# A change to a kernel

A Trainium2 kernel in Tile. Each change is traced through the code before it is run; then its result is given, and at the end why.

## The inputs

The reference program's inputs, by name, type and shape:

~~~text
x: float32 [1, 4096, 512]
ctx_1024: float32 [1, 3202, 512]
itok_BxS2_4_31999: int32 [1, 3202]
ctxb_2048x64: float32 [1, 3202, 64]
L0_xattn_A: float32 [64, 64]
L0_xattn_Bmat: float32 [512, 64]
L0_xattn_Cmat: float32 [64, 512]
L0_xattn_W_in: float32 [512, 512]
L0_xattn_b_in: float32 [512]
L0_xattn_W_qkv: float32 [1536, 512]
L0_xattn_b_qkv: float32 [1536]
L0_xattn_W_o: float32 [512, 512]
L0_xattn_b_o: float32 [512]
L0_xattn_W_prog: float32 [512, 64]
L0_xattn_b_prog: float32 [512]
L0_xattn_g1: float32 [512]
L0_xattn_beta1: float32 [512]
L0_xattn_g2: float32 [512]
L0_xattn_beta2: float32 [512]
~~~

## The kernel

This version passes the check below. Parts that the changes do not touch are left out, as marked.

~~~python
from contextlib import ExitStack
import concourse.bass as bass
import concourse.tile as tile
from concourse import mybir
from concourse.masks import make_identity
from concourse._compat import with_exitstack
F32 = mybir.dt.float32
BF16 = mybir.dt.bfloat16
I32 = mybir.dt.int32
AF = mybir.ActivationFunctionType
ALU = mybir.AluOpType
AX = mybir.AxisListType
PSUM = bass.MemoryType.PSUM
DRAM = bass.MemoryType.DRAM
T, S2, H, NH, HD, NS = 4096, 3202, 512, 8, 64, 64
P = 128
NC = H // P
NCH = 26
CK = 124
NDC = NCH // 2
GC = 4
QB = 512
NQB = T // QB
NT = QB // P
QU = QB // 2
LAG = 3
EPS = 1e-5
L = 16
WARM = 8
NCK = T // L // 2
TOL = 2.0**-21
def keys(c):
    return CK if c < GC else CK - 1
def key0(c):
    return c * (CK - 1) + min(c, GC)
# ... lines 36 to 58 left out
):
    nc = tc.nc
    dram = ctx.enter_context(tc.tile_pool(name="dram", bufs=1, space=DRAM))
    x1d = dram.tile([T, H], F32, name="x1d")
    kd = dram.tile([NC, NDC, P, 2 * CK], F32, name="kd")
    vd = dram.tile([NC, NDC, CK, 2, P], F32, name="vd")
    const = ctx.enter_context(tc.tile_pool(name="const", bufs=1))
    u = const.tile([P, L, NCK], F32, name="u")
    ident = const.tile([P, P], F32, name="ident")
    make_identity(nc, ident)
    ones = const.tile([P, HD], F32, name="ones")
    nc.vector.memset(ones, 1.0)
    neg_half = const.tile([P, 1], F32, name="neg_half")
    nc.gpsimd.memset(neg_half, -0.5)
    g1s = const.tile([P, NC], F32, name="g1s")
    be1s = const.tile([P, NC], F32, name="be1s")
    g2s = const.tile([P, NC], F32, name="g2s")
    be2s = const.tile([P, NC], F32, name="be2s")
    bqkv = const.tile([P, 3 * NC], F32, name="bqkv")
    wc = const.tile([P, NC, NS], F32, name="wc")
    bu = const.tile([P, 1], F32, name="bu")
    rowb = const.tile([P, H], F32, name="rowb")
    modb = const.tile([P, H], F32, name="modb")
    a_t = const.tile([P, P], F32, name="a_t")
    nc.vector.memset(a_t, 0.0)
    actx = ctx.enter_context(ExitStack())
    kv = actx.enter_context(tc.tile_pool(name="kv", bufs=1))
    wq = kv.tile([P, NC, H], F32, name="wq")
    wo = kv.tile([P, NC, H], F32, name="wo")
    ln = actx.enter_context(tc.tile_pool(name="ln", bufs=2))
    def normalize(xt, n, name, later=False, pool=None):
        pool = pool or ln
        st = pool.tile([P, nc.vector.BN_STATS_DIM], F32, tag="st", name=f"st_{name}")
        nc.vector.bn_stats(st[:n], xt[:n])
        mv = pool.tile([P, nc.vector.BN_AGGR_DIM], F32, tag="mv", name=f"mv_{name}")
        nc.vector.bn_aggr(mv[:n], st[:n])
        ve = pool.tile([P, 1], F32, tag="ve", name=f"ve_{name}")
        nc.gpsimd.tensor_scalar(ve[:n], mv[:n, 1:2], EPS, None, ALU.add)
        rstd = pool.tile([P, 1], F32, tag="rstd", name=f"rstd_{name}")
        nc.gpsimd.tensor_tensor(rstd[:n], ve[:n], neg_half[:n], ALU.pow)
        nmr = pool.tile([P, 1], F32, tag="nmr", name=f"nmr_{name}")
        nc.gpsimd.tensor_scalar(
            nmr[:n], mv[:n, 0:1], rstd[:n], -1.0, ALU.mult, ALU.mult
        )
        def scaled():
            xh = pool.tile([P, H], F32, tag="xh", name=f"xh_{name}")
            nc.scalar.activation(
                xh[:n], xt[:n], AF.Identity, bias=nmr[:n], scale=rstd[:n]
            )
            return xh
        return scaled if later else scaled()
    def transposes(pool, tag, xh, n, name):
        tp = pool.tile([P, NC, P], F32, tag=tag, name=f"tp_{name}")
        for c in range(NC):
            nc.tensor.transpose(
                tp[:, c, :n], xh[:n, c * P : (c + 1) * P], ident[:n, :n]
            )
        return tp[:, :, :n]
    xp_ = actx.enter_context(tc.tile_pool(name="xp", bufs=2))
    xnp = actx.enter_context(tc.tile_pool(name="xnp", bufs=2))
    qp = actx.enter_context(tc.tile_pool(name="qp", bufs=6))
    ps_m = actx.enter_context(tc.tile_pool(name="ps_m", bufs=2, space=PSUM))
    qt = {}
    def queries(Q, fetched=None):
        xns = []
        for half in range(2):
            xn = xnp.tile([P, NC, QU], F32, tag="xn", name=f"xn_{Q}_{half}")
            xns.append(xn)
            for t in range(NT // 2):
                r = Q * QB + half * QU + t * P
                if fetched:
                    xt = fetched[:, half * (NT // 2) + t, :]
                else:
                    xt = xp_.tile([P, H], F32, tag="x", name=f"x_{r}", bufs=3)
                    nc.sync.dma_start(xt, x[r : r + P, :])
                    yield False
                scaled = normalize(xt, P, f"x{r}", later=True)
                yield False
                yield False
                xh = scaled()
                yield False
                tp = transposes(ps_m, "m", xh, P, f"x{r}")
                yield True
                nc.scalar.copy(xn[:, :, t * P : (t + 1) * P], tp)
                yield False
                yield False
        for hp in range(NC):
            pq = ps_m.tile([P, 512], F32, tag="m", name=f"pq_{Q}_{hp}")
            for half in range(2):
                for i in range(NC):
                    nc.tensor.matmul(
                        pq[:, half * QU : (half + 1) * QU],
                        wq[:, i, hp * P : (hp + 1) * P],
                        xns[half][:, i, :],
                        start=(i == 0),
                        stop=(i == NC - 1),
                    )
            yield True
            t = qp.tile([P, QB], F32, tag="q", name=f"q_{Q}_{hp}")
            nc.scalar.activation(
                t, pq, AF.Identity, bias=bias[:, hp : hp + 1], scale=HD**-0.5
            )
            qt[Q, hp] = t
            yield False
    prep = ExitStack()
    kps = prep.enter_context(tc.tile_pool(name="kps", bufs=2, space=PSUM))
    wp = prep.enter_context(tc.tile_pool(name="wkv", bufs=1))
    cin = prep.enter_context(tc.tile_pool(name="cin", bufs=3))
    ctp = prep.enter_context(tc.tile_pool(name="cT", bufs=2))
    wsrc = wqkv_t.rearrange("(c p) o -> p c o", p=P)
    bias = const.tile([P, 3 * NC], F32, name="bias")
    wk = wp.tile([P, NC, H], F32, name="wk")
    wv = wp.tile([P, NC, H], F32, name="wv")
    raw = [wp.tile([P, NC, H], F32, name=f"raw_{k}") for k in "qkv"]
    def fetch_w(k, queue, part=slice(0, NC)):
        queue.dma_start(raw[k][:, part], wsrc[:, part, k * H : (k + 1) * H])
    def gain(k, w):
        for i in range(NC):
            nc.vector.tensor_scalar(
                w[:, i, :], raw[k][:, i, :], g1s[:, i : i + 1], None, ALU.mult
            )
    def shift(k):
        pr = ps_m.tile([P, 512], F32, tag="m", name=f"pr_{k}")
        for i in range(NC):
            nc.tensor.matmul(
                pr[0:1, :], be1s[:, i : i + 1], raw[k][:, i, :],
                start=(i == 0), stop=(i == NC - 1),
            )
        yield
        row = wp.tile([1, H], F32, name=f"shift_{k}")
        nc.vector.tensor_copy(row, pr[0:1, :])
        yield
        pb = ps_m.tile([P, 512], F32, tag="m", name=f"pb_{k}")
        for o in range(NC):
            nc.tensor.matmul(
                pb[:, o : o + 1], row[:, o * P : (o + 1) * P], ones[0:1, 0:1],
                start=True, stop=True,
            )
        yield
        nc.vector.tensor_tensor(
            bias[:, k * NC : (k + 1) * NC],
            pb[:, :NC],
            bqkv[:, k * NC : (k + 1) * NC],
            ALU.add,
        )
        yield
    def side():
        fetch_w(0, nc.scalar)
        yield from shift(2)
        win = wp.tile([P, NC, H], F32, name="win")
        nc.scalar.dma_start(win, w_in.rearrange("(c p) i -> p c i", p=P))
        bm = wp.tile([P, NC, NS], F32, name="bm")
        nc.scalar.dma_start(bm, bmat.rearrange("(c p) s -> p c s", p=P))
        bi = wp.tile([P, NC], F32, name="bi")
# ... lines 213 to 215 left out
        cb = wp.tile([P, S2 // P, NS], F32, name="cb")
        a = S2 // P * P
        nc.scalar.dma_start(cb, ctxb[:a, :].rearrange("(p c) d -> p c d", p=P))
        cb2 = wp.tile([S2 - a, NS], F32, name="cb2")
        nc.scalar.dma_start(cb2, ctxb[a:, :])
        x0 = wp.tile([P, NT, H], F32, name="x0")
# ... lines 222 to 225 left out
        wp_t = wp.tile([NS, H], F32, name="wp_t")
        nc.scalar.dma_start(wp_t, wprog_t)
        for k in (0, NS):
            nc.scalar.dma_start(a_t[k : k + NS, k : k + NS], at)
        yield
        nc.scalar.dma_start(wo, wo_t.rearrange("(c p) o -> p c o", p=P))
        pw = ps_m.tile([P, 512], F32, tag="m", name="pw")
        for c in range(NC):
            nc.tensor.matmul(
                pw[:NS, :], bm[:, c, :], win[:, c, :], start=(c == 0), stop=(c == NC - 1)
            )
        yield
        wct = wp.tile([NS, H], F32, name="wct")
        nc.vector.tensor_copy(wct, pw[:NS, :])
        yield
        pt = ps_m.tile([P, NC, P], F32, tag="m", name="pt")
        for i in range(NC):
            nc.tensor.transpose(
                pt[:, i, :NS], wct[:, i * P : (i + 1) * P], ident[:NS, :NS]
            )
        yield
        wcr = wp.tile([P, NC, NS], F32, name="wcr")
        nc.vector.tensor_copy(wcr, pt[:, :, :NS])
        for i in range(NC):
            nc.vector.tensor_scalar(
                wc[:, i, :], wcr[:, i, :], g2s[:, i : i + 1], None, ALU.mult
            )
        yield
        pb = ps_m.tile([P, 512], F32, tag="m", name="pb")
        for c in range(NC):
            nc.tensor.matmul(
                pb[:NS, 0:1], bm[:, c, :], bi[:, c : c + 1], start=(c == 0), stop=False
            )
        for i in range(NC):
# ... lines 260 to 265 left out
        sums = wp.tile([P, NS], F32, name="sums")
        nc.vector.tensor_reduce(sums, cb.rearrange("p c d -> p d c"), AX.X, ALU.add)
        nc.scalar.dma_start(x0, x[:QB, :].rearrange("(t p) h -> p t h", p=P))
        yield
        pm = ps_m.tile([P, 512], F32, tag="m", name="pm")
        for i, t in enumerate((sums, cb2)):
            n = t.shape[0]
            nc.tensor.matmul(
                pm[:NS, 0:1], t, ones[:n, 0:1], start=(i == 0), stop=(i == 1)
            )
        yield
        mean = wp.tile([NS, 1], F32, name="mean")
        nc.vector.tensor_scalar(mean, pm[:NS, 0:1], 1.0 / S2, None, ALU.mult)
        yield
        for dst, terms in (
            (modb, [(mean, wp_t)]),
            (rowb, [(bias[:, 2 * NC + c : 2 * NC + c + 1], wo[:, c, :]) for c in range(NC)]),
        ):
            pr = ps_m.tile([P, 512], F32, tag="m", name="pr")
            for i, (left, right) in enumerate(terms):
                nc.tensor.matmul(
                    pr, left.to_broadcast([left.shape[0], P]), right,
                    start=(i == 0), stop=(i == len(terms) - 1),
                )
# ... lines 290 to 294 left out
    def load_chunk(c):
        if c < NCH:
            n = keys(c)
            xt = cin.tile([CK, H], F32, tag="cx", name=f"cx_{c}", bufs=8)
            nc.sync.dma_start(xt[:n], ctx_in[key0(c) : key0(c) + n, :])
            cxs[c] = xt
    def norm_chunk(c):
        if c < NCH:
            xhs[c] = normalize(cxs.pop(c), keys(c), f"c{c}", pool=cin)
    def turn_chunk(c):
        if c < NCH:
            g, n = c // GC, keys(c)
            if c % GC == 0:
                cts[g] = ctp.tile([P, NC, GC * CK], F32, tag="ct", name=f"ct_{g}")
            o = key0(c) - key0(g * GC)
            copy = nc.vector.tensor_copy if c % 2 else nc.scalar.copy
            copy(cts[g][:, :, o : o + n], transposes(kps, "t", xhs.pop(c), n, f"c{c}"))
    with tc.manual_schedule():
# ... lines 313 to 331 left out
        first = shift(1)
        for c in range(NCH):
# ... lines 334 to 337 left out
            pv = kps.tile([P, 512], F32, tag="v", name=f"pv_{c}")
# ... lines 339 to 347 left out
            vs = cin.tile([CK, NC, P], F32, tag="vs", name=f"vs_{c}")
# ... lines 349 to 362 left out
            for hp in range(NC):
                pk = kps.tile([P, 512], F32, tag="k", name=f"pk_{g}_{hp}")
# ... lines 365 to 372 left out
                ks = cin.tile([P, GC * CK], F32, tag="ks", name=f"ks_{g}_{hp}")
# ... lines 374 to 385 left out
    ps_s = lctx.enter_context(tc.tile_pool(name="ps_s", bufs=2, space=PSUM))
    ps_b = lctx.enter_context(tc.tile_pool(name="ps_b", bufs=1, space=PSUM))
    ps_o = lctx.enter_context(tc.tile_pool(name="ps_o", bufs=1, space=PSUM))
    accp = actx.enter_context(tc.tile_pool(name="accp", bufs=2))
    op = actx.enter_context(tc.tile_pool(name="op", bufs=6))
    small = actx.enter_context(tc.tile_pool(name="small", bufs=2))
    kp = lctx.enter_context(tc.tile_pool(name="kp", bufs=NDC))
    sp_ = lctx.enter_context(tc.tile_pool(name="sp_", bufs=NDC + LAG + 4))
    o_t = {}
    def scores(w, c):
        n, q = keys(2 * c), w["q"]
        s = ps_s.tile([P, 2, 2, QU], F32, tag="s", name=f"s_{w['name']}_{c}")
        for b in range(2):
            for a in range(2):
                r = slice(a * HD, (a + 1) * HD)
                nc.tensor.matmul(
                    s[:n, a, b, :],
                    kts[(*w["at"][:2], c)][r, b * n : (b + 1) * n],
                    q[r],
                    start=True,
                    stop=True,
                )
        t = sp_.tile([CK, 2, 2, QU], F32, tag="s", name=f"p_{w['name']}_{c}")
        w["s"][c] = t
        w["ps"] = s
        nc.scalar.copy(t[:n], s[:n])
    def running(w, c):
        n, s = keys(2 * c), w["ps"]
        if c == 0:
            w["top"] = w["s"][0]
            return
        before = w["top"]
        if c == 1:
            w["top"] = accp.tile([CK, 2, 2, QU], F32, tag="top", name=f"top_{w['name']}")
        nc.vector.tensor_tensor(w["top"][:n], s[:n], before[:n], ALU.max)
    def maximum(w):
        m = small.tile([P, 2, 2], F32, tag="m", name=f"m_{w['name']}")
        tps = []
        for t in range(2):
            tp = ps_m.tile([P, 2, 2, CK], F32, tag="m", name=f"tt_{w['name']}_{t}")
            tps.append(tp)
            for a in range(2):
                for b in range(2):
                    nc.tensor.transpose(
                        tp[:, a, b, :],
                        w["top"][:, a, b, t * P : (t + 1) * P],
                        ident[:CK, :CK],
                    )
        yield
        for t in range(2):
            nc.vector.tensor_reduce(
                m[:, t, :], tps[t].rearrange("p a b k -> p a (b k)"), AX.X, ALU.max
            )
        yield
        mb = ps_b.tile([P, 2, QU], F32, tag="b", name=f"mb_{w['name']}")
        w["mb"] = mb
        for t in range(2):
            for a in range(2):
                nc.tensor.transpose(
                    mb[:CK, a, t * P : (t + 1) * P],
                    m[:, t, a : a + 1].to_broadcast([P, CK]),
                    ident,
                )
    def subtract(w, c):
        n, t = keys(2 * c), w["s"][c]
        nc.vector.tensor_tensor(
            t[:n],
            t[:n],
            w["mb"][:n].unsqueeze(2).to_broadcast([n, 2, 2, QU]),
            ALU.subtract,
        )
    def weights(w, c):
        n, t = keys(2 * c), w["s"][c]
        nc.scalar.activation(t[:n], t[:n], AF.Exp)
        if w["last"] and c in PE_SUMS:
            return
        before = w.get("acc")
        if before is None:
            w["acc"] = t
            return
        if c == 1:
            w["acc"] = accp.tile([CK, 2, 2, QU], F32, tag="acc", name=f"acc_{w['name']}")
        nc.gpsimd.tensor_tensor(w["acc"][:n], t[:n], before[:n], ALU.add)
    def product(w, c):
        n, t = keys(2 * c), w["s"].pop(c)
        if c == 0:
            w["po"] = ps_o.tile([P, 2, QU], F32, tag="o", name=f"po_{w['name']}")
        for b in range(2):
            for a in range(2):
                nc.tensor.matmul(
                    w["po"][a * HD : (a + 1) * HD, 0, :],
                    vts[(*w["at"][:2], c)][:n, b, a * HD : (a + 1) * HD],
                    t[:n, a, b, :],
                    start=(c == 0 and b == 0),
                    stop=(c == NDC - 1 and b == 1),
                )
        if w["last"] and c in PE_SUMS:
            if c == PE_SUMS[0]:
                w["pd"] = ps_m.tile([P, 512], F32, tag="m", name=f"pd_{w['name']}")
            sums(w["pd"], t, n, c == PE_SUMS[0], False)
    def sums(pd, t, n, start, stop):
        for b in range(2):
            for a in range(2):
                nc.tensor.matmul(
                    pd[a * HD : (a + 1) * HD, :QU],
                    ones[:n],
                    t[:n, a, b, :],
                    start=(start and b == 0),
                    stop=(stop and b == 1),
                )
    def finish_last(w):
        Q, hp, half = w["at"]
        o = o_t[Q, hp][:, half * QU : (half + 1) * QU]
        nc.scalar.copy(o, w["po"][:, 0, :])
        sums(w["pd"], w["acc"], CK, False, True)
        rd = op.tile([P, QU], F32, tag="rd", name="rd_last", bufs=1)
        for t in range(2):
            nc.vector.reciprocal(
                rd[:, t * P : (t + 1) * P], w["pd"][:, t * P : (t + 1) * P]
            )
        nc.vector.tensor_tensor(o, o, rd, ALU.mult)
    def finish(w):
        Q, hp, half = w["at"]
        name = w["name"]
        if half == 0:
            o_t[Q, hp] = op.tile([P, QB], F32, tag="o", name=f"o_{Q}_{hp}")
        o = o_t[Q, hp][:, half * QU : (half + 1) * QU]
        nc.scalar.copy(o, w["po"][:, 0, :])
        acc = w["acc"]
        both = accp.tile([CK, 2, QU], F32, tag="both", name=f"both_{name}", bufs=1)
        nc.gpsimd.tensor_tensor(both, acc[:, :, 0, :], acc[:, :, 1, :], ALU.add)
        yield False
        yield False
        pd = ps_m.tile([P, 2, 2, CK], F32, tag="m", name=f"pd_{name}")
        for t in range(2):
            for a in range(2):
                nc.tensor.transpose(
                    pd[:, t, a, :], both[:, a, t * P : (t + 1) * P], ident[:CK, :CK]
                )
        yield True
        rd = small.tile([P, 2, 2], F32, tag="rd", name=f"rd_{name}")
        nc.vector.tensor_reduce(rd, pd, AX.X, ALU.add)
        nc.vector.reciprocal(rd, rd)
        wide = op.tile([P, 2, 2, HD], F32, tag="rd", name=f"wide_{name}", bufs=1)
        nc.scalar.copy(wide, rd.unsqueeze(3).to_broadcast([P, 2, 2, HD]))
        yield False
        yield False
        rb = ps_m.tile([P, 512], F32, tag="m", name=f"rb_{name}")
        for t in range(2):
            nc.tensor.transpose(
                rb[:, t * P : (t + 1) * P],
                wide[:, t].rearrange("p a d -> p (a d)"),
                ident,
            )
        yield True
        nc.vector.tensor_tensor(o, o, rb[:, :QU], ALU.mult)
        yield False
    def project(Q, tiles=range(NT), pools=None):
        xp, n_x, n_t = pools or (xp_, 3, 1)
        for t in tiles:
            r = Q * QB + t * P
            xt = xp.tile([P, H], F32, tag="x", name=f"xr_{r}", bufs=n_x)
            nc.sync.dma_start(xt, x[r : r + P, :])
            yield False
            nc.gpsimd.tensor_tensor(xt, xt, rowb, ALU.add)
            pa = ps_m.tile([P, H], F32, tag="m", name=f"pa_{r}")
            for c in range(NC):
                nc.tensor.matmul(
                    pa,
                    o_t[Q, c][:, t * P : (t + 1) * P],
                    wo[:, c, :],
                    start=(c == 0),
                    stop=(c == NC - 1),
                )
            yield True
            x1 = xp.tile([P, H], F32, tag="x1", name=f"x1_{r}")
            nc.vector.tensor_tensor(x1, pa, xt, ALU.add)
            scaled = normalize(x1, P, f"y{r}", later=True)
            xs = x1
            if Q == NQB - 1:
                nc.gpsimd.tensor_tensor(xt, x1, modb, ALU.add)
                xs = xt
            yield False
            yield False
            yield False
            xh = scaled()
            yield False
            nc.sync.dma_start(x1d[r : r + P, :], xs)
            tp = transposes(ps_m, "m", xh, P, f"y{r}")
            yield True
            xn = xp.tile([P, NC, P], F32, tag="xn2", name=f"xn2_{r}", bufs=n_t)
            nc.scalar.copy(xn, tp)
            yield False
            yield False
            half, c0 = divmod(r // L, NCK)
            hs = slice(half * NS, (half + 1) * NS)
            pu = ps_m.tile([P, P], F32, tag="m", name=f"pu_{r}")
            for c in range(NC):
                nc.tensor.matmul(
                    pu[hs], wc[:, c, :], xn[:, c, :], start=(c == 0), stop=(c == NC - 1)
                )
            yield True
            nc.vector.tensor_scalar(
                u[hs, :, c0 : c0 + P // L].rearrange("s j c -> s c j"),
                pu[hs].rearrange("s (c j) -> s c j", j=L),
                bu[hs],
                None,
                ALU.add,
            )
            yield False
    kts, vts = {}, {}
    def load_k(i, c):
        Q, hp, half = units[i]
        if half == 0:
            t = kp.tile([P, 2 * CK], F32, tag="k", name=f"k_{Q}_{hp}_{c}")
            n = 2 * keys(2 * c)
            nc.sync.dma_start(t[:, :n], kd[hp, c, :, :n])
            kts[Q, hp, c] = t
    def load_v(i, c):
        Q, hp, half = units[i]
        if half == 0:
            t = kp.tile([CK, 2, P], F32, tag="v", name=f"v_{Q}_{hp}_{c}")
            n = keys(2 * c)
            nc.sync.dma_start(t[:n], vd[hp, c, :n])
            vts[Q, hp, c] = t
    units = [(Q, hp, half) for Q in range(NQB) for hp in range(NC) for half in range(2)]
    steps = [(i, c) for i in range(len(units)) for c in range(NDC)]
    AHEAD = 4
    PE_SUMS = range(2, NDC, 2)
    ws, first, rest = {}, [], []
    held = {}
    def at(k):
        if 0 <= k < len(steps):
            return ws[steps[k][0]], steps[k][1]
    def background(more=True):
        for k, g in enumerate((first, rest)):
            for again in range(2):
                if not g or not (more or held.get(k)):
                    break
                was = held.get(k)
                held[k] = next(g[0], None)
                if held[k] is None:
                    g.pop(0)
                    continue
                if not was:
                    break
    with tc.manual_schedule():
        for g in range(AHEAD):
            load_k(*steps[g])
        for g in range(len(steps) + NDC + LAG + 2):
# ... lines 636 to 640 left out
            if g < len(steps):
                i, c = steps[g]
                Q, hp, half = units[i]
                if c == 0:
                    ws[i] = dict(
                        name=f"{Q}_{hp}_{half}", at=units[i], s={}, last=i == len(units) - 1,
                        q=qt[Q, hp][:, half * QU : (half + 1) * QU],
                    )
                    if (hp, half) == (1, 1) and Q + 1 < NQB:
                        rest.append(queries(Q + 1))
            now, prev, sub, exp, mul = at(g), at(g - 1), at(b), at(b - 1), at(b - 2)
            ends = {k: at(g - k)[0] for k in (1, 2, 3) if at(g - k) and at(g - k)[1] == NDC - 1}
            if 3 in ends and sub:
                subtract(*sub)
            if prev:
                running(*prev)
            if exp:
                weights(*exp)
            if now:
                scores(*now)
            if 3 not in ends and sub:
                subtract(*sub)
            if 2 in ends:
                next(ends[2]["max"])
            if mul:
                product(*mul)
                if mul[0]["last"] and mul[1] == NDC - 1:
                    finish_last(mul[0])
                elif mul[1] == NDC - 1:
                    first.append(finish(mul[0]))
                    if mul[0]["at"][1:] == (NC - 1, 1):
                        rest.insert(0, project(mul[0]["at"][0]))
            if 3 in ends:
                next(ends[3]["max"], None)
            background(more=1 not in ends)
            if 1 in ends:
                ends[1]["max"] = maximum(ends[1])
                next(ends[1]["max"])
        while first or rest:
            background()
    lctx.close()
    tp_ = ctx.enter_context(tc.tile_pool(name="tp_", bufs=1))
    x1r = x1d.rearrange("(v c j) o -> v j c o", v=2, j=L)
# ... lines 684 to 686 left out
    def fetch(v, j, c0, c1, name):
        if (v, j) not in rows or c0 == 0:
            rows[v, j] = tp_.tile([P, H], F32, tag="row", name=f"row_{name}_{v}_{j}", bufs=2 * L)
        t = rows[v, j][c0:c1]
        nc.sync.dma_start(t, x1r[v, j, c0:c1])
        if c0 == 0:
            nc.gpsimd.tensor_tensor(t, t, modb[:c1], ALU.add)
    tails = [project(NQB - 1, (t,), (tp_, NT, NT)) for t in range(NT)]
    for g in tails:
        next(g)
    for j in range(L):
        fetch(0, j, 0, NCK, "c")
        fetch(1, j, 0, done, "c")
    while tails:
        for g in list(tails):
            if next(g, None) is None:
                tails.remove(g)
    for j in range(L):
        fetch(1, j, done, NCK, "c")
    sp = tp_
    c2 = sp.tile([P, H], F32, name="c2")
    for k in (0, NS):
        nc.scalar.dma_start(c2[k : k + NS], cmat)
    a_half = sp.tile([P, P], F32, name="a_half")
    nc.vector.tensor_scalar(a_half, a_t, 0.5, None, ALU.mult)
    thp = ctx.enter_context(tc.tile_pool(name="thp", bufs=2))
    ps_z = ctx.enter_context(tc.tile_pool(name="ps_z", bufs=3, space=PSUM))
    ps_y = ctx.enter_context(tc.tile_pool(name="ps_y", bufs=3, space=PSUM))
    us = sp.tile([P, NCK], F32, name="us")
# ... lines 716 to 718 left out
    he = [sp.tile([P, NCK], F32, name=f"he{i}") for i in range(2)]
    h = sp.tile([P, L, NCK], F32, name="h")
    ok = sp.tile([P, NCK], F32, name="ok")
    def move(dst, t):
        nc.vector.tensor_copy(dst[:, 1:], t[:, : NCK - 1])
        nc.vector.tensor_copy(dst[NS:, 0:1], t[:NS, NCK - 1 :])
    def sweep(first, start, name, each=None):
        banks = {}
        for j in range(first, L):
            q = j // 4
            if q not in banks:
                z = ps_z.tile([P, 4, NCK], F32, tag="z", name=f"z_{name}_{q}")
# ... lines 731 to 747 left out
            th = thp.tile([P, NCK], F32, tag="th", name=f"th_{name}_{j}")
# ... lines 749 to 752 left out
    def output(j, name):
        s = thp.tile([P, NCK], F32, tag="st", name=f"st_{name}_{j}")
        nc.vector.scalar_tensor_tensor(s, h[:, j, :], 0.5, u[:, j, :], ALU.mult, ALU.add)
        pys = []
        for v in range(2):
            r = slice(v * NS, (v + 1) * NS)
            py = ps_y.tile([P, H], F32, tag="y", name=f"py_{name}_{j}_{v}")
            pys.append(py)
            nc.tensor.matmul(py, s[r], c2[r], start=True, stop=True)
        for v, py in enumerate(pys):
# ... lines 763 to 772 left out
    top = sp.tile([P, 1], F32, name="top")
# ... lines 774 to 777 left out
    df = sp.tile([P, NCK], F32, name="df")
# ... lines 779 to 784 left out
    bad = sp.tile([P, 1], F32, name="bad")
    nc.vector.tensor_reduce(bad, ok, AX.X, ALU.add, negate=True)
    nc.vector.tensor_scalar(bad, bad, float(NCK), None, ALU.add)
    pbad = ps_y.tile([P, H], F32, tag="y", name="pbad")
    nc.tensor.matmul(pbad[0:1, 0:1], bad, ones[:, 0:1], start=True, stop=True)
    nbad = sp.tile([1, 1], I32, name="nbad")
# ... lines 791 to 801 left out
def _columns(a):
    return a.reshape(-1, P).T
_L = "L0_xattn_"
_INS = [
# ... lines 806 to 824 left out
def kernel(**inputs):
# ... lines 826 to 832 left out
    for name, lay in _INS:
# ... lines 834 to 836 left out
        args.append(
            nc.dram_tensor(
# ... lines 839 to 841 left out
    args.append(nc.dram_tensor("out_dram", (T, H), F32, kind="ExternalOutput").ap())
# ... lines 843 to 847 left out
~~~

## The check

Each version is built for the chip and then run in the instruction-level simulator with its race detector on. The run must end, and the outputs must be finite and agree with the reference within bounds. A version can fail by a data race, a semaphore race, a deadlock, NaN or inf, wrong values, a read of memory that it has not written, or a refusal by the build. The simulator fills memory that was never written with NaN and refuses most reads of bytes that still belong to an earlier tile. Tile gives a tile its slot at its first write; tiles of one tag take their slots in the order in which the code first writes them, while other ready work may be reordered; a deadlock over slots is found when the kernel is built. The race detector takes semaphore waits and drains, with what follows from them, as order. Queue order serves between TensorE's matmuls and transposes, except in the row-tile case below; on another engine it does not order a compute instruction's write after an earlier compute instruction's read, whatever the distance. It also counts as data races, when nothing orders them, two engines on one PSUM bank and 32-partition quadrant, reads included; two matmuls from different row tiles of one tiling mode into one bank and quadrant; and two Pool instructions in which different Q7 cores both read or both write the same 16 partitions, the cores being counted from each operand's start partition. A wait on an engine's compute instruction covers its earlier compute instructions. Most reads of SBUF or PSUM bytes last written under another tensor's name are refused, padding included.

## Change 1, to the kernel above

~~~diff
--- before.py
+++ after.py
@@ -85,7 +85,7 @@
     kv = actx.enter_context(tc.tile_pool(name="kv", bufs=1))
     wq = kv.tile([P, NC, H], F32, name="wq")
     wo = kv.tile([P, NC, H], F32, name="wo")
-    ln = actx.enter_context(tc.tile_pool(name="ln", bufs=2))
+    ln = actx.enter_context(tc.tile_pool(name="ln", bufs=3))
     def normalize(xt, n, name, later=False, pool=None):
         pool = pool or ln
         st = pool.tile([P, nc.vector.BN_STATS_DIM], F32, tag="st", name=f"st_{name}")
@@ -107,6 +107,28 @@
             )
             return xh
         return scaled if later else scaled()
+    def normalized(xt, name, got):
+        xh = ln.tile([P, H], F32, tag="xh", name=f"xh_{name}")
+        total = ln.tile([P, 1], F32, tag="total", name=f"total_{name}")
+        nc.scalar.activation(xh, xt, AF.Identity, accum_out=total)
+        yield "head"
+        mean = ln.tile([P, 1], F32, tag="mean", name=f"mean_{name}")
+        nc.gpsimd.tensor_scalar(mean, total, -1.0 / H, None, ALU.mult)
+        yield "head"
+        yield "head"
+        square = ln.tile([P, 1], F32, tag="square", name=f"square_{name}")
+        nc.scalar.activation(xh, xt, AF.Square, bias=mean, accum_out=square)
+        yield "head"
+        ve = ln.tile([P, 1], F32, tag="ve", name=f"ve_{name}")
+        nc.gpsimd.tensor_scalar(ve, square, 1.0 / H, EPS, ALU.mult, ALU.add)
+        rstd = ln.tile([P, 1], F32, tag="rstd", name=f"rstd_{name}")
+        nc.gpsimd.tensor_tensor(rstd, ve, neg_half, ALU.pow)
+        nmr = ln.tile([P, 1], F32, tag="nmr", name=f"nmr_{name}")
+        nc.gpsimd.tensor_tensor(nmr, mean, rstd, ALU.mult)
+        yield "head"
+        yield "head"
+        nc.scalar.activation(xh, xt, AF.Identity, bias=nmr, scale=rstd)
+        got.append(xh)
     def transposes(pool, tag, xh, n, name):
         tp = pool.tile([P, NC, P], F32, tag=tag, name=f"tp_{name}")
         for c in range(NC):
@@ -115,51 +137,57 @@
             )
         return tp[:, :, :n]
     xp_ = actx.enter_context(tc.tile_pool(name="xp", bufs=2))
-    xnp = actx.enter_context(tc.tile_pool(name="xnp", bufs=2))
+    xnp = actx.enter_context(tc.tile_pool(name="xnp", bufs=1))
     qp = actx.enter_context(tc.tile_pool(name="qp", bufs=6))
-    ps_m = actx.enter_context(tc.tile_pool(name="ps_m", bufs=2, space=PSUM))
+    ps_m = actx.enter_context(tc.tile_pool(name="ps_m", bufs=1, space=PSUM))
+    ps_f = actx.enter_context(tc.tile_pool(name="ps_f", bufs=1, space=PSUM))
+    turns = [ps_m, ps_f]
+    def bank(name, shape=(P, 512)):
+        turns.reverse()
+        return turns[0].tile(list(shape), F32, tag="m", name=name)
     qt = {}
     def queries(Q, fetched=None):
-        xns = []
-        for half in range(2):
-            xn = xnp.tile([P, NC, QU], F32, tag="xn", name=f"xn_{Q}_{half}")
-            xns.append(xn)
-            for t in range(NT // 2):
-                r = Q * QB + half * QU + t * P
-                if fetched:
-                    xt = fetched[:, half * (NT // 2) + t, :]
-                else:
-                    xt = xp_.tile([P, H], F32, tag="x", name=f"x_{r}", bufs=3)
-                    nc.sync.dma_start(xt, x[r : r + P, :])
-                    yield False
-                scaled = normalize(xt, P, f"x{r}", later=True)
-                yield False
-                yield False
-                xh = scaled()
-                yield False
-                tp = transposes(ps_m, "m", xh, P, f"x{r}")
-                yield True
-                nc.scalar.copy(xn[:, :, t * P : (t + 1) * P], tp)
-                yield False
-                yield False
+        xn = xnp.tile([P, NC, QB], F32, tag="xn", name=f"xn_{Q}")
+        def load(t):
+            r = Q * QB + t * P
+            xt = xp_.tile([P, H], F32, tag="x", name=f"x_{r}", bufs=3)
+            nc.sync.dma_start(xt, x[r : r + P, :])
+            return xt
+        for t in range(NT):
+            name = f"x{Q}_{t}"
+            if fetched:
+                xh = normalize(fetched[:, t, :], P, name)
+                yield "pe"
+                tp = transposes(turns[t % 2], "m", xh, P, name)
+            else:
+                xt, got = load(t), []
+                yield "head"
+                yield "head"
+                yield from normalized(xt, name, got)
+                yield "pe"
+                tp = transposes(ps_m, "m", got[0], P, name)
+            yield "head"
+            nc.scalar.copy(xn[:, :, t * P : (t + 1) * P], tp)
         for hp in range(NC):
-            pq = ps_m.tile([P, 512], F32, tag="m", name=f"pq_{Q}_{hp}")
-            for half in range(2):
-                for i in range(NC):
-                    nc.tensor.matmul(
-                        pq[:, half * QU : (half + 1) * QU],
-                        wq[:, i, hp * P : (hp + 1) * P],
-                        xns[half][:, i, :],
-                        start=(i == 0),
-                        stop=(i == NC - 1),
-                    )
-            yield True
+            name = f"pq_{Q}_{hp}"
+            yield "pe"
+            pq = bank(name) if fetched else ps_m.tile([P, 512], F32, tag="m", name=name)
+            for i in range(NC):
+                nc.tensor.matmul(
+                    pq,
+                    wq[:, i, hp * P : (hp + 1) * P],
+                    xn[:, i, :],
+                    start=(i == 0),
+                    stop=(i == NC - 1),
+                )
+                if i < NC - 1 and not fetched:
+                    yield "pe"
+            yield "head"
             t = qp.tile([P, QB], F32, tag="q", name=f"q_{Q}_{hp}")
             nc.scalar.activation(
                 t, pq, AF.Identity, bias=bias[:, hp : hp + 1], scale=HD**-0.5
             )
             qt[Q, hp] = t
-            yield False
     prep = ExitStack()
     kps = prep.enter_context(tc.tile_pool(name="kps", bufs=2, space=PSUM))
     wp = prep.enter_context(tc.tile_pool(name="wkv", bufs=1))
@@ -178,7 +206,7 @@
                 w[:, i, :], raw[k][:, i, :], g1s[:, i : i + 1], None, ALU.mult
             )
     def shift(k):
-        pr = ps_m.tile([P, 512], F32, tag="m", name=f"pr_{k}")
+        pr = bank(f"pr_{k}")
         for i in range(NC):
             nc.tensor.matmul(
                 pr[0:1, :], be1s[:, i : i + 1], raw[k][:, i, :],
@@ -188,7 +216,7 @@
         row = wp.tile([1, H], F32, name=f"shift_{k}")
         nc.vector.tensor_copy(row, pr[0:1, :])
         yield
-        pb = ps_m.tile([P, 512], F32, tag="m", name=f"pb_{k}")
+        pb = bank(f"pb_{k}")
         for o in range(NC):
             nc.tensor.matmul(
                 pb[:, o : o + 1], row[:, o * P : (o + 1) * P], ones[0:1, 0:1],
@@ -229,7 +257,7 @@
             nc.scalar.dma_start(a_t[k : k + NS, k : k + NS], at)
         yield
         nc.scalar.dma_start(wo, wo_t.rearrange("(c p) o -> p c o", p=P))
-        pw = ps_m.tile([P, 512], F32, tag="m", name="pw")
+        pw = bank("pw")
         for c in range(NC):
             nc.tensor.matmul(
                 pw[:NS, :], bm[:, c, :], win[:, c, :], start=(c == 0), stop=(c == NC - 1)
@@ -238,7 +266,7 @@
         wct = wp.tile([NS, H], F32, name="wct")
         nc.vector.tensor_copy(wct, pw[:NS, :])
         yield
-        pt = ps_m.tile([P, NC, P], F32, tag="m", name="pt")
+        pt = bank("pt", (P, NC, P))
         for i in range(NC):
             nc.tensor.transpose(
                 pt[:, i, :NS], wct[:, i * P : (i + 1) * P], ident[:NS, :NS]
@@ -251,7 +279,7 @@
                 wc[:, i, :], wcr[:, i, :], g2s[:, i : i + 1], None, ALU.mult
             )
         yield
-        pb = ps_m.tile([P, 512], F32, tag="m", name="pb")
+        pb = bank("pb")
         for c in range(NC):
             nc.tensor.matmul(
                 pb[:NS, 0:1], bm[:, c, :], bi[:, c : c + 1], start=(c == 0), stop=False
@@ -267,7 +295,7 @@
         nc.vector.tensor_reduce(sums, cb.rearrange("p c d -> p d c"), AX.X, ALU.add)
         nc.scalar.dma_start(x0, x[:QB, :].rearrange("(t p) h -> p t h", p=P))
         yield
-        pm = ps_m.tile([P, 512], F32, tag="m", name="pm")
+        pm = bank("pm")
         for i, t in enumerate((sums, cb2)):
             n = t.shape[0]
             nc.tensor.matmul(
@@ -281,7 +309,7 @@
             (modb, [(mean, wp_t)]),
             (rowb, [(bias[:, 2 * NC + c : 2 * NC + c + 1], wo[:, c, :]) for c in range(NC)]),
         ):
-            pr = ps_m.tile([P, 512], F32, tag="m", name="pr")
+            pr = bank("pr")
             for i, (left, right) in enumerate(terms):
                 nc.tensor.matmul(
                     pr, left.to_broadcast([left.shape[0], P]), right,
@@ -400,7 +428,7 @@
                 r = slice(a * HD, (a + 1) * HD)
                 nc.tensor.matmul(
                     s[:n, a, b, :],
-                    kts[(*w["at"][:2], c)][r, b * n : (b + 1) * n],
+                    kts[w["i"], c][r, b * n : (b + 1) * n],
                     q[r],
                     start=True,
                     stop=True,
@@ -420,10 +448,8 @@
         nc.vector.tensor_tensor(w["top"][:n], s[:n], before[:n], ALU.max)
     def maximum(w):
         m = small.tile([P, 2, 2], F32, tag="m", name=f"m_{w['name']}")
-        tps = []
         for t in range(2):
-            tp = ps_m.tile([P, 2, 2, CK], F32, tag="m", name=f"tt_{w['name']}_{t}")
-            tps.append(tp)
+            tp = ps_f.tile([P, 2, 2, CK], F32, tag="m", name=f"tt_{w['name']}_{t}")
             for a in range(2):
                 for b in range(2):
                     nc.tensor.transpose(
@@ -431,12 +457,11 @@
                         w["top"][:, a, b, t * P : (t + 1) * P],
                         ident[:CK, :CK],
                     )
-        yield
-        for t in range(2):
+            yield
             nc.vector.tensor_reduce(
-                m[:, t, :], tps[t].rearrange("p a b k -> p a (b k)"), AX.X, ALU.max
-            )
-        yield
+                m[:, t, :], tp.rearrange("p a b k -> p a (b k)"), AX.X, ALU.max
+            )
+            yield
         mb = ps_b.tile([P, 2, QU], F32, tag="b", name=f"mb_{w['name']}")
         w["mb"] = mb
         for t in range(2):
@@ -446,6 +471,7 @@
                     m[:, t, a : a + 1].to_broadcast([P, CK]),
                     ident,
                 )
+        yield
     def subtract(w, c):
         n, t = keys(2 * c), w["s"][c]
         nc.vector.tensor_tensor(
@@ -474,7 +500,7 @@
             for a in range(2):
                 nc.tensor.matmul(
                     w["po"][a * HD : (a + 1) * HD, 0, :],
-                    vts[(*w["at"][:2], c)][:n, b, a * HD : (a + 1) * HD],
+                    vts[w["i"], c][:n, b, a * HD : (a + 1) * HD],
                     t[:n, a, b, :],
                     start=(c == 0 and b == 0),
                     stop=(c == NDC - 1 and b == 1),
@@ -505,50 +531,57 @@
             )
         nc.vector.tensor_tensor(o, o, rd, ALU.mult)
     def finish(w):
+        name, acc = w["name"], w["acc"]
         Q, hp, half = w["at"]
-        name = w["name"]
         if half == 0:
             o_t[Q, hp] = op.tile([P, QB], F32, tag="o", name=f"o_{Q}_{hp}")
         o = o_t[Q, hp][:, half * QU : (half + 1) * QU]
         nc.scalar.copy(o, w["po"][:, 0, :])
-        acc = w["acc"]
         both = accp.tile([CK, 2, QU], F32, tag="both", name=f"both_{name}", bufs=1)
         nc.gpsimd.tensor_tensor(both, acc[:, :, 0, :], acc[:, :, 1, :], ALU.add)
-        yield False
-        yield False
-        pd = ps_m.tile([P, 2, 2, CK], F32, tag="m", name=f"pd_{name}")
+        yield "head"
+        yield "head"
+        yield "head"
+        yield "pe"
+        pd = ps_f.tile([P, 2, 2, CK], F32, tag="m", name=f"pd_{name}")
         for t in range(2):
             for a in range(2):
                 nc.tensor.transpose(
                     pd[:, t, a, :], both[:, a, t * P : (t + 1) * P], ident[:CK, :CK]
                 )
-        yield True
+        yield "head"
         rd = small.tile([P, 2, 2], F32, tag="rd", name=f"rd_{name}")
-        nc.vector.tensor_reduce(rd, pd, AX.X, ALU.add)
+        wide = op.tile([P, 2, 2, HD], F32, tag="rd", name=f"wide_{name}", bufs=1)
+        junk = wide.rearrange("p t a d -> p (t a d)")[:, :CK]
+        for t in range(2):
+            for a in range(2):
+                nc.scalar.activation(
+                    junk, pd[:, t, a, :], AF.Identity, accum_out=rd[:, t, a : a + 1]
+                )
+        yield "head"
         nc.vector.reciprocal(rd, rd)
-        wide = op.tile([P, 2, 2, HD], F32, tag="rd", name=f"wide_{name}", bufs=1)
         nc.scalar.copy(wide, rd.unsqueeze(3).to_broadcast([P, 2, 2, HD]))
-        yield False
-        yield False
-        rb = ps_m.tile([P, 512], F32, tag="m", name=f"rb_{name}")
+        yield "head"
+        yield "pe"
+        rb = ps_f.tile([P, 512], F32, tag="m", name=f"rb_{name}")
         for t in range(2):
             nc.tensor.transpose(
                 rb[:, t * P : (t + 1) * P],
                 wide[:, t].rearrange("p a d -> p (a d)"),
                 ident,
             )
-        yield True
+        yield "head"
         nc.vector.tensor_tensor(o, o, rb[:, :QU], ALU.mult)
-        yield False
-    def project(Q, tiles=range(NT), pools=None):
-        xp, n_x, n_t = pools or (xp_, 3, 1)
+    def project(Q, tiles, pools=None):
+        xp, n_x, n_t, ps = pools or (xp_, 3, 2, ps_m)
         for t in tiles:
             r = Q * QB + t * P
             xt = xp.tile([P, H], F32, tag="x", name=f"xr_{r}", bufs=n_x)
             nc.sync.dma_start(xt, x[r : r + P, :])
-            yield False
+            yield "head"
             nc.gpsimd.tensor_tensor(xt, xt, rowb, ALU.add)
-            pa = ps_m.tile([P, H], F32, tag="m", name=f"pa_{r}")
+            yield "pe"
+            pa = ps.tile([P, H], F32, tag="m", name=f"pa_{r}")
             for c in range(NC):
                 nc.tensor.matmul(
                     pa,
@@ -557,78 +590,82 @@
                     start=(c == 0),
                     stop=(c == NC - 1),
                 )
-            yield True
+                if c < NC - 1:
+                    yield "pe"
+            yield "head"
             x1 = xp.tile([P, H], F32, tag="x1", name=f"x1_{r}")
             nc.vector.tensor_tensor(x1, pa, xt, ALU.add)
-            scaled = normalize(x1, P, f"y{r}", later=True)
-            xs = x1
-            if Q == NQB - 1:
+            if pools:
+                scaled = normalize(x1, P, f"y{r}", later=True)
                 nc.gpsimd.tensor_tensor(xt, x1, modb, ALU.add)
-                xs = xt
-            yield False
-            yield False
-            yield False
-            xh = scaled()
-            yield False
-            nc.sync.dma_start(x1d[r : r + P, :], xs)
-            tp = transposes(ps_m, "m", xh, P, f"y{r}")
-            yield True
+                yield "head"
+                got = [scaled()]
+                nc.sync.dma_start(x1d[r : r + P, :], xt)
+            else:
+                got = []
+                yield "head"
+                nc.sync.dma_start(x1d[r : r + P, :], x1)
+                yield from normalized(x1, f"y{r}", got)
+            yield "pe"
+            tp = transposes(ps, "m", got[0], P, f"y{r}")
+            yield "head"
             xn = xp.tile([P, NC, P], F32, tag="xn2", name=f"xn2_{r}", bufs=n_t)
             nc.scalar.copy(xn, tp)
-            yield False
-            yield False
+            yield "pe"
             half, c0 = divmod(r // L, NCK)
             hs = slice(half * NS, (half + 1) * NS)
-            pu = ps_m.tile([P, P], F32, tag="m", name=f"pu_{r}")
+            pu = ps.tile([P, P], F32, tag="m", name=f"pu_{r}")
             for c in range(NC):
                 nc.tensor.matmul(
                     pu[hs], wc[:, c, :], xn[:, c, :], start=(c == 0), stop=(c == NC - 1)
                 )
-            yield True
-            nc.vector.tensor_scalar(
+            yield "head"
+            nc.scalar.activation(
                 u[hs, :, c0 : c0 + P // L].rearrange("s j c -> s c j"),
                 pu[hs].rearrange("s (c j) -> s c j", j=L),
-                bu[hs],
-                None,
-                ALU.add,
-            )
-            yield False
+                AF.Identity,
+                bias=bu[hs],
+            )
     kts, vts = {}, {}
     def load_k(i, c):
-        Q, hp, half = units[i]
-        if half == 0:
-            t = kp.tile([P, 2 * CK], F32, tag="k", name=f"k_{Q}_{hp}_{c}")
-            n = 2 * keys(2 * c)
-            nc.sync.dma_start(t[:, :n], kd[hp, c, :, :n])
-            kts[Q, hp, c] = t
+        t = kp.tile([P, 2 * CK], F32, tag="k", name=f"k_{i}_{c}", bufs=AHEAD + 2)
+        n = 2 * keys(2 * c)
+        nc.sync.dma_start(t[:, :n], kd[units[i][1], c, :, :n])
+        kts[i, c] = t
     def load_v(i, c):
-        Q, hp, half = units[i]
-        if half == 0:
-            t = kp.tile([CK, 2, P], F32, tag="v", name=f"v_{Q}_{hp}_{c}")
-            n = keys(2 * c)
-            nc.sync.dma_start(t[:n], vd[hp, c, :n])
-            vts[Q, hp, c] = t
+        t = kp.tile([CK, 2, P], F32, tag="v", name=f"v_{i}_{c}", bufs=AHEAD + 5)
+        n = keys(2 * c)
+        nc.sync.dma_start(t[:n], vd[units[i][1], c, :n])
+        vts[i, c] = t
     units = [(Q, hp, half) for Q in range(NQB) for hp in range(NC) for half in range(2)]
     steps = [(i, c) for i in range(len(units)) for c in range(NDC)]
     AHEAD = 4
     PE_SUMS = range(2, NDC, 2)
-    ws, first, rest = {}, [], []
-    held = {}
+    ws = {}
+    beside = {"finish": [], "a": [], "b": [], "queries": []}
+    waits, owner = {}, []
     def at(k):
         if 0 <= k < len(steps):
             return ws[steps[k][0]], steps[k][1]
-    def background(more=True):
-        for k, g in enumerate((first, rest)):
-            for again in range(2):
-                if not g or not (more or held.get(k)):
-                    break
-                was = held.get(k)
-                held[k] = next(g[0], None)
-                if held[k] is None:
-                    g.pop(0)
-                    continue
-                if not was:
-                    break
+    def advance(k, what):
+        if not beside[k] or waits.get(k, "head") != what:
+            return False
+        waits[k] = next(beside[k][0], None)
+        if waits[k] is None:
+            beside[k].pop(0)
+            waits.pop(k)
+        return True
+    def heads():
+        for k in beside:
+            if advance(k, "head") and owner == [k]:
+                owner.clear()
+    def tail():
+        if advance("finish", "pe"):
+            return
+        for k in owner or ("a", "b", "queries"):
+            if advance(k, "pe"):
+                owner[:] = [k]
+                break
     with tc.manual_schedule():
         for g in range(AHEAD):
             load_k(*steps[g])
@@ -643,41 +680,47 @@
                 Q, hp, half = units[i]
                 if c == 0:
                     ws[i] = dict(
-                        name=f"{Q}_{hp}_{half}", at=units[i], s={}, last=i == len(units) - 1,
+                        i=i, name=f"{Q}_{hp}_{half}", at=units[i], s={}, last=i == len(units) - 1,
                         q=qt[Q, hp][:, half * QU : (half + 1) * QU],
                     )
-                    if (hp, half) == (1, 1) and Q + 1 < NQB:
-                        rest.append(queries(Q + 1))
+                    if (hp, half) == (1, 0) and Q + 1 < NQB:
+                        beside["queries"].append(queries(Q + 1))
             now, prev, sub, exp, mul = at(g), at(g - 1), at(b), at(b - 1), at(b - 2)
             ends = {k: at(g - k)[0] for k in (1, 2, 3) if at(g - k) and at(g - k)[1] == NDC - 1}
             if 3 in ends and sub:
                 subtract(*sub)
             if prev:
                 running(*prev)
+            for k in (2, 3):
+                if k in ends:
+                    next(ends[k]["max"])
             if exp:
                 weights(*exp)
+            heads()
             if now:
                 scores(*now)
             if 3 not in ends and sub:
                 subtract(*sub)
-            if 2 in ends:
-                next(ends[2]["max"])
             if mul:
                 product(*mul)
                 if mul[0]["last"] and mul[1] == NDC - 1:
                     finish_last(mul[0])
                 elif mul[1] == NDC - 1:
-                    first.append(finish(mul[0]))
+                    beside["finish"].append(finish(mul[0]))
+                    waits["finish"] = "head"
+                    advance("finish", "head")
                     if mul[0]["at"][1:] == (NC - 1, 1):
-                        rest.insert(0, project(mul[0]["at"][0]))
-            if 3 in ends:
-                next(ends[3]["max"], None)
-            background(more=1 not in ends)
-            if 1 in ends:
-                ends[1]["max"] = maximum(ends[1])
-                next(ends[1]["max"])
-        while first or rest:
-            background()
+                        for k in range(2):
+                            beside["ab"[k]].append(project(mul[0]["at"][0], range(k, NT, 2)))
+            for k in (1, 2, 3):
+                if k in ends:
+                    w = ends[k]
+                    if k == 1:
+                        w["max"] = maximum(w)
+                    next(w["max"])
+            if not ends:
+                tail()
+        assert not any(beside.values()), beside
     lctx.close()
     tp_ = ctx.enter_context(tc.tile_pool(name="tp_", bufs=1))
     x1r = x1d.rearrange("(v c j) o -> v j c o", v=2, j=L)
@@ -691,7 +734,9 @@
         nc.sync.dma_start(t, x1r[v, j, c0:c1])
         if c0 == 0:
             nc.gpsimd.tensor_tensor(t, t, modb[:c1], ALU.add)
-    tails = [project(NQB - 1, (t,), (tp_, NT, NT)) for t in range(NT)]
+    lastx = ExitStack()
+    ps_t = lastx.enter_context(tc.tile_pool(name="ps_t", bufs=5, space=PSUM))
+    tails = [project(NQB - 1, (t,), (tp_, NT, NT, ps_t)) for t in range(NT)]
     for g in tails:
         next(g)
     for j in range(L):
@@ -701,6 +746,7 @@
         for g in list(tails):
             if next(g, None) is None:
                 tails.remove(g)
+    lastx.close()
     for j in range(L):
         fetch(1, j, done, NCK, "c")
     sp = tp_
~~~

### Trace

1. The diff, in order.
- `ln` goes from 2 to 3 buffers.
- `normalized` is a new generator: ScalarE sums with `accum_out`, Pool arithmetic, tags xh, total, mean, square, ve, rstd, nmr.
- `xnp` becomes one [P, NC, QB] tile; `ps_m` has 1 slot, `ps_f` is new with 1, and `bank` alternates them.
- `queries` yields "head"/"pe"; `shift` and `side` take `bank`.
- `scores`/`product` index K/V by unit; `maximum` uses `ps_f` one half at a time.
- `finish` uses `ps_f` and sums on ScalarE into `rd`, with `wide` as scratch.
- `project` splits its matmuls and moves the `u` write to ScalarE.
- K/V load per unit, 6 and 9 slots. The driver becomes `heads`/`tail`/`owner`.
- The tail projections get `ps_t`, 5 slots.

2. PSUM banks. In preparation kps has t, v, k at 2 each = 6, plus ps_m and ps_f = 8. In the loop a score tile is 2*2*256*4 = 4096 bytes, two banks, so ps_s takes 4; ps_b 1, ps_o 1, ps_m 1, ps_f 1 = 8. In the tail 2+5 = 7, and `lastx.close()` precedes ps_z 3 + ps_y 3 + 2 = 8. All fit.

3. SBUF. Preparation is about 14.9K const, 16.4K kv, 6.9K ln, 14.3K xp, 8.2K xn, 12.3K q, 76.6K wkv, 35.1K cin and 15.9K ctp: near 200,600 bytes from printed tiles, against about 208 KiB usable by the Trainium skill's SBUF page (224 KiB less 16 KiB scratch). In the loop kp is 6*992+9*1024 = 15,168, where 13 of each took about 26K; the total is near 202,200. Neither is within 5 KiB.

4. Are the new statistics right? `mean` holds -total/H; Square with that bias sums (x-mean)^2; `ve` is square/H+EPS; pow -0.5 gives rstd; nmr = mean*rstd = -mean*rstd in the usual sign. The value is correct. All tiles are written before being read, and the three ScalarE writes of xh are on one tile, whose order Tile tracks. Pool sees only SBUF operands starting at partition 0.

5. Does `finish` read unwritten bytes? `junk` is the first 124 of 256 columns of `wide`, written only. The four `accum_out` cells fill `rd`; `nc.scalar.copy(wide, ...)` then rewrites all of it before the rb transposes. Closed.

6. The phases, per unit of 13 steps. `ends` fills at phases 0, 1, 2, where `tail()` is skipped. Lines 636 to 640 are left out; the loop length `NDC + LAG + 2` and `at(b - 2)` put `b` at g-16, so products end at phase 4. `finish` is appended at 4, takes heads at 5 and 6, reaches "pe" at 7, pd at tail 7, sums at 8, reciprocal at 9, "pe" and rb at 10, final multiply at 11. The next finish comes at 4 of the following unit, so the overwrite `waits["finish"] = "head"` never meets an unfinished one.

7. Can `ps_f` deadlock? `maximum`: tt_0 transposed at phase 0, reduced early in 1, tt_1 written late in 1, reduced early in 2, mb late in 2. The finish uses are 7–8 and 10–11. No overlap: each read is issued before the next first write. For `ps_b`, the previous unit's last subtract is placed at the top of phase 2 by `if 3 in ends and sub`, before the new mb.

8. Can two generators hold `ps_m`? `owner[:] = [k]` restricts the tail to one generator until its next head step, and that step evacuates (`x1` add, xn copy, `u`, `q`). So a half-open accumulation group, such as pa split over four tails, has the bank to itself. `w["pd"]` in the last unit takes `ps_m` long after a and b end (step 9), and no queries remain.

9. Are queries ready for `qt[Q, hp]`? Let T = 0 at the start of a Q. Free tail phases are 3, 4, 5, 6, 8, 9, 11, 12. a and b are appended at T17: a's first pa runs at T19, 21, 22, 24; b's at T25, 29, 30, 31; a's tp at T32 and pu at T34; a's second pa ends T43; b's second ends T51; a finishes T57, b T62. Queries start T26: transposes at T35, T57, T68, T77; pq_0 at T81–84; q_0 written T85, q_1 T91, q_2 T98, q_3 T104. The need is T104 for q_0. It holds. For Q = 0 there is no project and it is quicker.

10. Slots in that schedule. `qp` has 6: q_3 of the next Q needs this Q's hp 1 released, whose scores end at T51, long before. `op` "o" has 6: the next hp 2 is first written at T82, after the last pa at T51. xh, x: a, b and queries hold at most one each, 3 slots. x1 and xn2: two users, 2 slots. pa c=3 at T24 (phase 11) follows that step's `heads()`, which issued the final multiply. Everything is drained before the assert.

11. K/V slots. Loading K four steps ahead keeps 5 live, of 6. The V load call is in the left-out lines; the old code with 13 slots reused over two halves only bounds its lead at about 13 steps. With a lead of AHEAD from `b`, 7 tiles are live of 9; this cannot be settled from the printed lines.

12. `bank` in preparation. Could alternation hand out a held bank? `shift(1)` and `side` may interleave. Each allocates, and its next step evacuates, so stepped alternately they take m and f in turn: pr_1 on one, pr_2 on the other, then pb likewise. A mixed parity could deadlock, but their driving lines are not printed. Fetched queries hold one bank at a time.

13. The tail. Four projections in lockstep write four xh into 3 `ln` slots before the first transposes in code order. This part is outside `manual_schedule`, so g0's transposes, being ready, may be scheduled before g3's write. The same applies to rstd and nmr: g0's scaled activation can precede g3's statistics. For ps_t, four open pa groups fit 5 slots; tp_1 waits on pa_0, released by an add that depends on nothing later. No cycle.

14. `u` on ScalarE: `pu[hs]`, `bu[hs]` and `u[hs]` share start partition 0 or 64, output SBUF; legal.

15. Weighing: no fault was found. The riskiest access is the single `ps_m` bank shared by three generators, closed by `for k in owner or ("a", "b", "queries")`. Remaining risk lies in the unprinted V load and preparation driving, which could deadlock. The forecast is a pass.

Verdict before the run: it passes the check (chance of passing: 80 in 100).

### Result

The version passed the check. It also gave the right result on a Trainium2 chip.

## Why change 1 passed

A near version deadlocked:

~~~text
DeadlockException: Deadlock detected!
Tile xh_y384_4614 (needed by I-4616, InstActivation from kernel.py::113) is waiting for a slot of tag 'xh' of pool 'ln' (bufs=2); all of that tag's slots are held by xh_x2_1_4249, xh_y256_4416.
Tile v_1_2_0_4879 (needed by I-4880, InstDMACopy from kernel.py::642) is waiting for a slot of tag 'v' of pool 'kp' (bufs=13); all of that tag's slots are held by v_1_1_0_4244, v_1_1_10_4493, v_1_1_11_4517, v_1_1_12_4545, v_1_1_1_4265, v_1_1_2_4291, v_1_1_3_4313, v_1_1_4_4339, v_1_1_5_4363, v_1_1_6_4383, v_1_1_7_4410, v_1_1_8_4438, v_1_1_9_4465.
If the tiles on a line above must be live at the same time, raise bufs= for their tag or give some of them another tag.
[cut]
~~~

From that version to this one (the hunks that bear on the fault; 4 others are left out):

~~~diff
--- before.py
+++ after.py
@@ -86,5 +86,5 @@
     wq = kv.tile([P, NC, H], F32, name="wq")
     wo = kv.tile([P, NC, H], F32, name="wo")
-    ln = actx.enter_context(tc.tile_pool(name="ln", bufs=2))
+    ln = actx.enter_context(tc.tile_pool(name="ln", bufs=3))
     def normalize(xt, n, name, later=False, pool=None):
         pool = pool or ln
@@ -629,17 +629,13 @@
     kts, vts = {}, {}
     def load_k(i, c):
-        Q, hp, half = units[i]
-        if half == 0:
-            t = kp.tile([P, 2 * CK], F32, tag="k", name=f"k_{Q}_{hp}_{c}")
-            n = 2 * keys(2 * c)
-            nc.sync.dma_start(t[:, :n], kd[hp, c, :, :n])
-            kts[Q, hp, c] = t
+        t = kp.tile([P, 2 * CK], F32, tag="k", name=f"k_{i}_{c}", bufs=AHEAD + 2)
+        n = 2 * keys(2 * c)
+        nc.sync.dma_start(t[:, :n], kd[units[i][1], c, :, :n])
+        kts[i, c] = t
     def load_v(i, c):
-        Q, hp, half = units[i]
-        if half == 0:
-            t = kp.tile([CK, 2, P], F32, tag="v", name=f"v_{Q}_{hp}_{c}")
-            n = keys(2 * c)
-            nc.sync.dma_start(t[:n], vd[hp, c, :n])
-            vts[Q, hp, c] = t
+        t = kp.tile([CK, 2, P], F32, tag="v", name=f"v_{i}_{c}", bufs=AHEAD + 5)
+        n = keys(2 * c)
+        nc.sync.dma_start(t[:n], vd[units[i][1], c, :n])
+        vts[i, c] = t
     units = [(Q, hp, half) for Q in range(NQB) for hp in range(NC) for half in range(2)]
     steps = [(i, c) for i in range(len(units)) for c in range(NDC)]
~~~

The place nearest to breaking is tag `xh` in pool `ln`. Projection generators "a" and "b" and `queries` each hold one `xh` from the first `nc.scalar.activation(xh, ...)` to their transposes, and `tail()` serves `owner or ("a", "b", "queries")`, so `queries` waits longest.

With step 0 at the start of a Q, the code gives: queries' second `xh` is written at 38 and transposed at 57; a's second is written at 45 and transposed at 55; b's second is written at 53. From 53 three are live. `ln` with `bufs=3` holds them.

The near version had `bufs=2`. Its message names exactly this trio: `xh_y384` waits while `xh_x2_1` and `xh_y256` hold both slots. Both releasing transposes stand later in the code, which runs under `tc.manual_schedule()`.

The line on `v_1_2_0` is likely a consequence: the 13 `v_1_1` tiles are freed by products of the second half, at steps 57 to 69, behind the blocked activation. The per-unit loads with `bufs=AHEAD + 5` also differ; which edit alone suffices was not run.

Rule, from the message and the code: tiles of one tag live together need as many slots. The first kernel served projections and queries one at a time from `rest`. The chip result was right.

The trace in hindsight. Step 10 decided it, with "a, b and queries hold at most one each, 3 slots", on the schedule of step 9. The recount confirms step 9: a's second pa ends at 43, b's at 51, the query transposes fall at 35, 57, 68 and 77, and q_0 to q_3 at 85, 91, 98 and 104. Step 10 did not say that all three slots really are in use from 53.

Steps 11 and 12 rested on left-out lines (the V load call, the preparation driving). Step 13 guessed that four `xh` in 3 slots would be reordered by the scheduler. The pass settles all three as free of deadlock in the build.

To carry over. When a change lets several generators interleave under `tc.manual_schedule()`, count for each tag they share how many tiles are live at once, including the generator that is served last, and compare that with `bufs`.
